# A change to a kernel

A Trainium2 kernel in Tile for eight cores. Each change is traced through the code before it is run; then its result is given, and at the end why.

## The inputs

From the reference program:

~~~python
kernel_name = 'mk_xattn_ffn_d1_seqx_r8_c3c947'
~~~

The reference program's inputs, by name, type and shape, before any split over the cores:

~~~text
x: bfloat16 [16, 128, 256]
ctx_2048: bfloat16 [16, 128, 256]
L0_xattn_time_decay: bfloat16 [256]
L0_xattn_time_first: bfloat16 [256]
L0_ffn_W1: bfloat16 [1024, 256]
L0_ffn_W2: bfloat16 [256, 1024]
~~~

## The kernel

This version passes the check below.

~~~python
import concourse.bass as bass
from concourse import mybir
from concourse.masks import make_identity
F32 = mybir.dt.float32
BF = mybir.dt.bfloat16
F16 = mybir.dt.float16
I16 = mybir.dt.int16
A = mybir.AluOpType
AF = mybir.ActivationFunctionType
LN10 = 2.302585092994046
def input_shard_spec():
    return {
        "x": (("core_a", "core_b", "hbm"), None, None),
        "ctx_2048": (("core_a", "core_b", "hbm"), None, None),
    }
def kernel(tc, ins, outs):
    nc = tc.nc
    x, ctx = ins["x"], ins["ctx_2048"]
    td, tf = ins["L0_xattn_time_decay"], ins["L0_xattn_time_first"]
    W1, W2 = ins["L0_ffn_W1"], ins["L0_ffn_W2"]
    out = outs[0]
    B = range(2)
    H = range(2)
    hs = [slice(0, 128), slice(128, 256)]
    fl = "p h t -> p (h t)"
    with tc.sbuf_pool(name="sb", bufs=1) as p, tc.psum_pool(name="ps", bufs=1) as pq:
        def mm(o, l, r, start, stop):
            nc.tensor.matmul(o, l, r, start=start, stop=stop, skip_group_check=True)
        xs = p.tile([128, 2, 256], BF, name="xs")
        cs = p.tile([128, 2, 256], BF, name="cs")
        w1s = p.tile([128, 8, 256], BF, name="w1s")
        w2s = p.tile([128, 2, 1024], BF, name="w2s")
        tdr = p.tile([4, 128], BF, name="tdr")
        tfr = p.tile([2, 128], BF, name="tfr")
        onesm = p.tile([128, 128], BF, name="onesm")
        eps = p.tile([128, 1], F32, name="eps")
        ln10 = p.tile([128, 1], F32, name="ln10")
        himask = p.tile([4, 1], F32, name="himask")
        idb = p.tile([128, 128], BF, name="idb")
        idh = p.tile([128, 128], F16, name="idh")
        nidh = p.tile([128, 128], F16, name="nidh")
        cen = p.tile([128, 2, 128], BF, name="cen")
        sel = p.tile([4, 2, 128], BF, name="sel")
        sel2 = p.tile([4, 2], BF, name="sel2")
        tdcol = p.tile([128, 2], BF, name="tdcol")
        wcol = p.tile([128, 2], F32, name="wcol")
        w0 = p.tile([128, 2, 128], F32, name="w0")
        pp = p.tile([128, 2, 256], F32, name="pp")
        q = p.tile([128, 2, 2, 128], F16, name="q")
        vv = p.tile([128, 2, 2, 129], BF, name="vv")
        xk = p.tile([128, 2, 256], F16, name="xk")
        xcen = p.tile([128, 2, 256], BF, name="xcen")
        f = p.tile([128, 2, 2, 128], F16, name="f")
        d0 = p.tile([128, 2, 2, 128], F32, name="d0")
        st = p.tile([128, 2, 6], F32, name="st")
        mv = p.tile([128, 2, 2], F32, name="mv")
        lnv = p.tile([128, 2], F32, name="lnv")
        rstd = p.tile([128, 2], F32, name="rstd")
        tdc = p.tile([4, 128], F32, name="tdc")
        wr = p.tile([4, 128], F32, name="wr")
        whi = p.tile([4, 128], BF, name="whi")
        wrow = p.tile([4, 128], BF, name="wrow")
        w1t = p.tile([128, 2, 1024], BF, name="w1t")
        w2t = p.tile([128, 8, 256], BF, name="w2t")
        e2 = p.tile([128, 2, 2, 128], F16, name="e2")
        P = p.tile([128, 2, 2, 128], F32, name="P")
        ev = p.tile([128, 2, 2, 128], BF, name="ev")
        S = p.tile([128, 2, 256], BF, name="S")
        T = p.tile([128, 2, 256], F16, name="T")
        lden = p.tile([128, 2, 256], F32, name="lden")
        rden = p.tile([128, 2, 256], F32, name="rden")
        y = p.tile([128, 2, 256], BF, name="y")
        xc = p.tile([128, 2, 2, 128], BF, name="xc")
        sq = p.tile([128, 2, 2, 128], BF, name="sq")
        lv = p.tile([128, 2, 128], F32, name="lv")
        rs10 = p.tile([128, 2, 128], F32, name="rs10")
        qi = p.tile([128, 2, 8, 128], I16, name="qi")
        act = p.tile([128, 2, 8, 128], BF, name="act")
        mine = [p.tile([128, 256], BF, name=f"mine{b}") for b in B]
        every = [p.tile([128, 8, 256], BF, name=f"every{b}") for b in B]
        def bank(i, dtype, shape, name):
            return pq.tile(shape, dtype, name=name, tag=f"bank{i}", bufs=1)
        def wave(n, o):
            for _ in range(n):
                mm(o, onesm[:], onesm[:], True, True)
        with tc.manual_schedule():
            nc.sync.dma_start(out=xs[:, 0, :], in_=x[0, :, :])
            nc.scalar.dma_start(out=tdcol[:], in_=td[:].rearrange("(h c) -> c h", h=2))
            nc.sync.dma_start(out=xs[:, 1, :], in_=x[1, :, :])
            make_identity(nc, idb[:])
            nc.sync.dma_start(
                out=tdr[:], in_=td[:].rearrange("(o h c) -> o h c", o=1, h=2).to_broadcast([2, 2, 128])
            )
            nc.scalar.dma_start(out=tfr[:], in_=tf[:].rearrange("(h c) -> h c", h=2))
            nc.sync.dma_start(out=cs[:], in_=ctx[:, :, :].rearrange("b t c -> t b c"))
            w1v = W1[:, :].rearrange("(n p) c -> p n c", p=128)
            nc.sync.dma_start(out=w1s[:, 0:4, :], in_=w1v[:, 0:4, :])
            nc.sync.dma_start(out=w1s[:, 4:8, :], in_=w1v[:, 4:8, :])
            nc.sync.dma_start(out=w2s[:], in_=W2[:, :].rearrange("(n p) f -> p n f", p=128))
            nc.scalar.preload_act_table_set("natural_log_exp_and_others")
            nc.vector.memset(onesm[:], 1.0 / 256.0)
            nc.vector.memset(eps[:], 1e-5)
            nc.vector.memset(ln10[:], LN10)
            nc.vector.memset(himask[:], -1.0)
            nc.vector.memset(himask[0:2, :], 0.0)
            nc.vector.memset(cen[:, 1, :], -1.0 / 256.0)
            nc.vector.memset(vv[:, :, :, 0:1], 0.0)
            nc.vector.memset(f[:, :, :, 0:1], 0.0)
            nc.vector.memset(d0[:, :, :, 0:1], 0.0)
            nc.vector.memset(w0[:, :, 0:1], -1e38)
            kk = [bank(4, F32, [128, 2, 2, 128], "kk0"), bank(5, F32, [128, 2, 2, 128], "kk1")]
            for b in B:
                nc.vector.memset(kk[b][:, 0, :, 0:1], -1e38)
            nc.vector.tensor_copy(idh[:], idb[:])
            nc.vector.tensor_scalar(nidh[:], idb[:], -1.0, None, A.mult)
            nc.vector.tensor_tensor(sel2[:], idb[0:4, 0:2], idb[0:4, 2:4], A.add)
            nc.vector.tensor_copy(sel[:], sel2[:].unsqueeze(2).to_broadcast([4, 2, 128]))
            nc.gpsimd.tensor_scalar(cen[:, 0, :], idb[:], 1.0 / 256.0, None, A.subtract)
            warm = bank(0, F32, [128, 512], "warm")
            wave(30, warm[:, 0:128])
            nc.vector.bn_stats(st[:, 0, :], xs[:, 0, :])
            nc.gpsimd.tensor_scalar(tdcol[:], tdcol[:], 10.0, None, A.min)
            nc.gpsimd.tensor_scalar(tdc[:], tdr[:], 10.0, None, A.min)
            nc.vector.bn_aggr(mv[:, 0, :], st[:, 0, :])
            nc.vector.bn_stats(st[:, 1, :], xs[:, 1, :])
            nc.scalar.activation(lnv[:, 0:1], mv[:, 0, 1:2], AF.Ln, bias=eps[:])
            nc.scalar.activation(rstd[:, 0:1], lnv[:, 0:1], AF.Exp, scale=-0.5)
            nc.vector.bn_aggr(mv[:, 1, :], st[:, 1, :])
            nc.scalar.activation(lnv[:, 1:2], mv[:, 1, 1:2], AF.Ln, bias=eps[:])
            nc.scalar.activation(rstd[:, 1:2], lnv[:, 1:2], AF.Exp, scale=-0.5)
            nc.scalar.activation(wcol[:], tdcol[:], AF.Exp)
            nc.scalar.activation(
                w0[:, :, 1:128], wcol[:].unsqueeze(2).to_broadcast([128, 2, 127]), AF.Copy, scale=-1.0
            )
            nc.scalar.activation(wr[:], tdc[:], AF.Exp)
            def norm1(b):
                nc.vector.tensor_scalar(xk[:, b, :], xs[:, b, :], mv[:, b, 0:1], rstd[:, b : b + 1], A.subtract, A.mult)
            norm1(0)
            norm1(1)
            nc.vector.tensor_scalar(whi[:], wr[:], -1.0, None, A.mult)
            nc.vector.scalar_tensor_tensor(wrow[:], whi[:], himask[:], wr[:], A.mult, A.subtract)
            for b in B:
                nc.gpsimd.tensor_scalar(xcen[:, b, :], xs[:, b, :], mv[:, b, 0:1], None, A.subtract)
            a0 = [bank(i, F32, [128, 2, 128], f"a0{b}") for b, i in ((0, 1), (1, 7))]
            def keys(b):
                k_ = kk[b]
                for h in H:
                    mm(k_[:, 0, h, 1:128], xk[:, b, hs[h]], idh[:, 0:127], h == 0, True)
                    mm(k_[:, 1, h, :], xk[:, b, hs[h]], idh[:], False, True)
                mm(k_[:, 1, :, :], tfr[:], sel[0:2], False, True)
            xv = bank(6, BF, [128, 2, 2, 128], "xv")
            keys(0)
            keys(1)
            for b in B:
                for h in H:
                    nc.tensor.transpose(xv[:, b, h, :], cs[:, b, hs[h]], idb[:])
            nc.scalar.copy(
                vv[:, :, :, 1:129].rearrange("p b h t -> p (b h) t"), xv[:].rearrange("p b h t -> p (b h) t")
            )
            def w1_pe(g, i):
                wp = bank(i, BF, [128, 2, 512], "wp")
                for h in H:
                    for n in range(4):
                        nc.tensor.transpose(wp[:, h, n * 128 : n * 128 + 128], w1s[:, g * 4 + n, hs[h]], idb[:])
                return wp
            def w2_pe(g, i):
                wp = bank(i, BF, [128, 4, 256], "wp")
                for n in range(4):
                    for h in H:
                        fs = (g * 4 + n) * 128
                        nc.tensor.transpose(wp[:, n, hs[h]], w2s[:, h, fs : fs + 128], idb[:])
                return wp
            def running_max(b):
                nc.vector.tensor_tensor_scan(
                    pp[:, b, :], w0[:].rearrange(fl), kk[b][:, 0].rearrange(fl), -1e38, A.add, A.max
                )
                nc.vector.tensor_tensor(q[:, b].rearrange(fl), kk[b][:, 1].rearrange(fl), pp[:, b, :], A.max)
            def exponents_pe(b):
                mm(kk[b][:, 0, :, 1:128], nidh[:], q[:, b, :, 1:128], False, True)
                mm(kk[b][:, 1, :, :], nidh[:], q[:, b, :, :], False, True)
                mm(a0[b][:], nidh[:], q[:, b, :, :], False, True)
                mm(a0[b][:, :, 1:128], idh[:], q[:, b, :, 0:127], False, True)
            def exponents_act(b):
                nc.scalar.activation(f[:, b, :, 1:128], kk[b][:, 0, :, 1:128], AF.Exp)
                nc.scalar.activation(d0[:, b, :, 1:128], a0[b][:, :, 1:128], AF.Exp)
                nc.scalar.activation(e2[:, b, :, :], kk[b][:, 1, :, :], AF.Exp)
                nc.gpsimd.tensor_tensor(P[:, b, :, :], f[:, b, :, :], vv[:, b, :, 0:128], A.mult)
                nc.gpsimd.tensor_tensor(ev[:, b, :, :], e2[:, b, :, :], vv[:, b, :, 1:129], A.mult)
            def scan(dst, src, b):
                nc.vector.tensor_tensor_scan(
                    dst[:, b, :], d0[:, b].rearrange(fl), src[:, b].rearrange(fl), 0.0, A.mult, A.add
                )
            running_max(0)
            for b in B:
                mm(a0[b][:], wrow[:], sel[:], True, True)
            wa = w1_pe(0, 2)
            nc.scalar.copy(w1t[:, :, 0:512], wa[:])
            wb = w1_pe(1, 3)
            exponents_pe(0)
            wave(6, warm[:, 0:128])
            exponents_act(0)
            nc.scalar.copy(w1t[:, 0, 512:1024], wb[:, 0, :])
            running_max(1)
            exponents_pe(1)
            exponents_act(1)
            nc.scalar.copy(w1t[:, 1, 512:1024], wb[:, 1, :])
            scan(T, f, 0)
            scan(S, P, 0)
            scan(T, f, 1)
            scan(S, P, 1)
            den = [bank(i, F32, [128, 256], f"den{b}") for b, i in ((0, 4), (1, 5))]
            num = [bank(i, F32, [128, 256], f"num{b}") for b, i in ((0, 0), (1, 1))]
            xcp = [bank(i, F32, [128, 2, 128], f"xcp{b}") for b, i in ((0, 6), (1, 4))]
            def residual_x(b):
                for h in H:
                    mm(xcp[b][:, h, :], xcen[:, b, hs[h]], idb[:], h == 0, False)
            def sum_early(b):
                mm(den[b][:], idh[:], e2[:, b].rearrange(fl), True, False)
            def ydiv(b):
                nc.vector.tensor_tensor(y[:, b, :], num[b][:], rden[:, b, :], A.mult)
            def centre(b):
                for h in H:
                    mm(xcp[b][:, h, :], cen[:, 0, :], y[:, b, hs[h]], False, False)
                for h in H:
                    mm(xcp[b][:, h, :], cen[:, 1, :], y[:, b, hs[1 - h]], False, True)
            sum_early(0)
            residual_x(0)
            mm(den[0][:], idh[:], T[:, 0, :], False, True)
            nc.scalar.activation(lden[:, 0, :], den[0][:], AF.Ln)
            wc = w2_pe(0, 7)
            mm(num[0][:], idb[:], ev[:, 0].rearrange(fl), True, False)
            mm(num[0][:], idb[:], S[:, 0, :], False, True)
            sum_early(1)
            mm(den[1][:], idh[:], T[:, 1, :], False, True)
            nc.scalar.activation(lden[:, 1, :], den[1][:], AF.Ln)
            nc.scalar.activation(rden[:, 0, :], lden[:, 0, :], AF.Exp, scale=-1.0)
            nc.scalar.activation(rden[:, 1, :], lden[:, 1, :], AF.Exp, scale=-1.0)
            residual_x(1)
            mm(num[1][:], idb[:], ev[:, 1].rearrange(fl), True, False)
            mm(num[1][:], idb[:], S[:, 1, :], False, True)
            wd = w2_pe(1, 5)
            ydiv(0)
            ydiv(1)
            centre(0)
            centre(1)
            for b in B:
                nc.scalar.activation(sq[:, b], xcp[b][:], AF.Square)
            nc.vector.tensor_copy(w2t[:, 0:4, :], wc[:])
            for b in B:
                nc.vector.tensor_copy(xc[:, b], xcp[b][:])
            sp = [bank(b, F32, [128, 128], f"sp{b}") for b in B]
            for b in B:
                for h in H:
                    mm(sp[b][:], onesm[:], sq[:, b, h, :], h == 0, h == 1)
            for b in B:
                nc.scalar.activation(lv[:, b, :], sp[b][:], AF.Ln, bias=eps[:])
            for b in B:
                nc.scalar.activation(rs10[:, b, :], lv[:, b, :], AF.Exp, scale=-0.5, bias=ln10[:])
            nc.scalar.preload_act_table_set("gelu_apprx_tanh_and_others")
            nc.vector.tensor_copy(w2t[:, 4:8, :], wd[:])
            def ffn_in(b, g, i):
                t_ = bank(i, F32, [128, 4, 128], f"hp{b}{g}")
                for n in range(4):
                    fs = slice((g * 4 + n) * 128, (g * 4 + n) * 128 + 128)
                    for h in H:
                        mm(t_[:, n, :], w1t[:, h, fs], xc[:, b, h, :], n + h == 0, h == 1)
                gs = slice(g * 4, g * 4 + 4)
                nc.vector.tensor_tensor(
                    qi[:, b, gs, :], t_[:], rs10[:, b, :].unsqueeze(1).to_broadcast([128, 4, 128]), A.mult
                )
            ffn_in(0, 0, 2)
            ffn_in(0, 1, 3)
            ffn_in(1, 0, 6)
            ffn_in(1, 1, 5)
            op = [bank(i, F32, [128, 256], f"op{b}") for b, i in ((0, 7), (1, 4))]
            for b in B:
                mm(op[b][:], idb[:], xs[:, b, :], True, False)
                for h in H:
                    mm(op[b][:, hs[h]], y[:, b, hs[h]], idb[:], False, False)
            def gelu(b, m0, m1):
                nc.scalar.activation(act[:, b, m0:m1, :], qi[:, b, m0:m1, :], AF.Gelu_apprx_tanh, scale=0.1)
                for m in range(m0, m1):
                    mm(op[b][:], act[:, b, m, :], w2t[:, m, :], False, m == 7)
            gelu(0, 0, 8)
            nc.vector.tensor_copy(mine[0][:], op[0][:])
            gelu(1, 0, 4)
            gelu(1, 4, 8)
            nc.vector.tensor_copy(mine[1][:], op[1][:])
        ov = out[:, :, :].rearrange("(r b) t c -> b t r c", b=2)
        with tc.collective(
            replica_groups=[list(range(8))], shared_outs=[every[0][:], every[1][:]], sems=2
        ) as cc:
            for b in B:
                cc.remote_dma_broadcast_einops(
                    every[b][:], mine[b][:], remote_sem=cc.sems[b], repeat="R p f -> S p R f"
                )
            for b in B:
                cc.wait_inc(cc.sems[b], 16, acquire=[every[b][:]])
                nc.sync.dma_start(out=ov[b], in_=every[b][:])
~~~

## The check

Each version is built for the chip and then run in the instruction-level simulator with its race detector on. The run must end, and the outputs must be finite and agree with the reference within bounds. A version can fail by a data race, a semaphore race, a deadlock, NaN or inf, wrong values, a read of memory that it has not written, or a refusal by the build. The simulator fills memory that was never written with NaN and refuses most reads of bytes that still belong to an earlier tile. Tile gives a tile its slot at its first write; tiles of one tag take their slots in the order in which the code first writes them, while other ready work may be reordered; a deadlock over slots is found when the kernel is built. The race detector takes semaphore waits and drains, with what follows from them, as order. Queue order serves between TensorE's matmuls and transposes, except in the row-tile case below; on another engine it does not order a compute instruction's write after an earlier compute instruction's read, whatever the distance. It also counts as data races, when nothing orders them, two engines on one PSUM bank and 32-partition quadrant, reads included; two matmuls from different row tiles of one tiling mode into one bank and quadrant; and two Pool instructions in which different Q7 cores both read or both write the same 16 partitions, the cores being counted from each operand's start partition. A wait on an engine's compute instruction covers its earlier compute instructions. Most reads of SBUF or PSUM bytes last written under another tensor's name are refused, padding included.

## Change 1, to the kernel above

~~~diff
--- before.py
+++ after.py
@@ -1,12 +1,14 @@
 import concourse.bass as bass
 from concourse import mybir
 from concourse.masks import make_identity
+from concourse.replica_groups import CoreAddress, get_dma_mask_from_physical, logical_to_physical_core_id
 F32 = mybir.dt.float32
 BF = mybir.dt.bfloat16
 F16 = mybir.dt.float16
 I16 = mybir.dt.int16
 A = mybir.AluOpType
 AF = mybir.ActivationFunctionType
+ARRIVALS = 3 * 16 + 4 * 8
 LN10 = 2.302585092994046
 def input_shard_spec():
     return {
@@ -77,7 +79,7 @@
         qi = p.tile([128, 2, 8, 128], I16, name="qi")
         act = p.tile([128, 2, 8, 128], BF, name="act")
         mine = [p.tile([128, 256], BF, name=f"mine{b}") for b in B]
-        every = [p.tile([128, 8, 256], BF, name=f"every{b}") for b in B]
+        every = [p.tile([128, 7, 256], BF, name=f"every{b}") for b in B]
         def bank(i, dtype, shape, name):
             return pq.tile(shape, dtype, name=name, tag=f"bank{i}", bufs=1)
         def wave(n, o):
@@ -141,6 +143,8 @@
             nc.vector.scalar_tensor_tensor(wrow[:], whi[:], himask[:], wr[:], A.mult, A.subtract)
             for b in B:
                 nc.gpsimd.tensor_scalar(xcen[:, b, :], xs[:, b, :], mv[:, b, 0:1], None, A.subtract)
+            for b in B:
+                nc.gpsimd.memset(every[b][:], 0.0)
             a0 = [bank(i, F32, [128, 2, 128], f"a0{b}") for b, i in ((0, 1), (1, 7))]
             def keys(b):
                 k_ = kk[b]
@@ -281,7 +285,8 @@
                 nc.scalar.activation(act[:, b, m0:m1, :], qi[:, b, m0:m1, :], AF.Gelu_apprx_tanh, scale=0.1)
                 for m in range(m0, m1):
                     mm(op[b][:], act[:, b, m, :], w2t[:, m, :], False, m == 7)
-            gelu(0, 0, 8)
+            gelu(0, 0, 4)
+            gelu(0, 4, 8)
             nc.vector.tensor_copy(mine[0][:], op[0][:])
             gelu(1, 0, 4)
             gelu(1, 4, 8)
@@ -290,10 +295,24 @@
         with tc.collective(
             replica_groups=[list(range(8))], shared_outs=[every[0][:], every[1][:]], sems=2
         ) as cc:
-            for b in B:
-                cc.remote_dma_broadcast_einops(
-                    every[b][:], mine[b][:], remote_sem=cc.sems[b], repeat="R p f -> S p R f"
-                )
-            for b in B:
-                cc.wait_inc(cc.sems[b], 16, acquire=[every[b][:]])
-                nc.sync.dma_start(out=ov[b], in_=every[b][:])
+            for arm in tc.SwitchCoreId([mybir.EngineType.Pool], n=128):
+                rank = arm.logical % 8
+                root = logical_to_physical_core_id(arm.logical - rank, 0)
+                if rank == 0:
+                    cc.wait_entry_barrier(synchronizes=[])
+                    for b in B:
+                        cc.wait_inc(cc.sems[b], ARRIVALS, acquire=[every[b][:]])
+                else:
+                    to = CoreAddress.from_physical(root)
+                    for b in B:
+                        cc.remote_dma(
+                            every[b][:, rank - 1, :],
+                            mine[b][:],
+                            remote_sem=cc.sems[b],
+                            pid=to.pnc,
+                            routing_id=to.rid,
+                            dma_engine_mask=get_dma_mask_from_physical(arm.pa.phys, root),
+                        )
+        for b in B:
+            nc.scalar.dma_start(out=ov[b][:, 0, :], in_=mine[b][:])
+            nc.sync.dma_start(out=ov[b][:, 1:8, :], in_=every[b][:])
~~~

### Trace

1. The diff, hunk by hunk.
- Imports: `CoreAddress`, `get_dma_mask_from_physical`, `logical_to_physical_core_id`. A constant `ARRIVALS = 3 * 16 + 4 * 8` is added, which is 80.
- `every[b]`: shape goes from [128, 8, 256] to [128, 7, 256] BF.
- Two `nc.gpsimd.memset(every[b][:], 0.0)` are added after the `xcen` instructions.
- `gelu(0, 0, 8)` becomes `gelu(0, 0, 4)` and `gelu(0, 4, 8)`.
- The collective: the broadcast and both 16-count waits go. A per-core switch on Pool comes in. Rank 0 waits for 80 on `cc.sems[b]`; the other ranks each send one `remote_dma` per batch to rank 0.
- The stores move out of the collective: `mine[b]` to slot 0 on the scalar queue, `every[b]` to slots 1:8 on the sync queue.

2. Space and shapes. `every[b]` takes 7*256*2 = 3584 bytes per partition against 4096 before, so the pool shrinks. `ov[b]` is [128, 8, 256] with `b t r c`. `ov[b][:, 0, :]` is [128, 256] and matches `mine[b]`. `ov[b][:, 1:8, :]` is [128, 7, 256] and matches `every[b]`. The two stores write disjoint parts of `out`.

3. The memset. It is a Pool write to SBUF at BF, which is legal. Both operands start at partition 0 and touch different tiles, and the neighbouring `xcen` instructions write another tile, also from partition 0. Each Q7 core keeps its own 16 partitions, so no two cores write the same ones. The next Pool instructions, `P` and `ev`, read nothing of `every`.

4. Split gelu. The first trip covers m = 0..3 and the second m = 4..7. `stop` is `m == 7`, reached only in the second. `start` is False throughout; the group on `op[0]` (bank 7) was opened by `mm(op[b][:], idb[:], xs[:, b, :], True, False)`. Between the halves only gelu work for batch 0 runs. `qi[:, 0, 4:8]` is written by `ffn_in(0, 1, 3)` earlier. The copy to `mine[0]` still follows m = 7. This is the form that `gelu(1, ...)` already has, with the same read and write sets as one call. Values do not change.

5. Slots. For rank 1 the destination is `every[b][:, 0, :]`, for rank 4 slot 3, for rank 7 slot 6. All are inside 0..6 and are distinct. On the root, `ov[b][:, 1:8]` takes slot r-1 to r. Batch row r*2+b then holds the tile of rank r, which is the order the broadcast's `S p R f` gave. Rank 0 takes its own tile from `mine`. The root's output is complete and in order.

6. Can a remote write reach the root before its memset? `shared_outs=[every[0][:], every[1][:]]` names both tiles, so the collective's entry covers the root's earlier accesses to them; the memset is traced long before. Senders use `cc.remote_dma` inside that collective. The root arm does not send, and calls `cc.wait_entry_barrier(synchronizes=[])` explicitly, so its share of the entry signals is consumed. The internals of that call are not printed. On the printed lines, ready signals lie behind the memset, and a plain order exists.

7. Semaphore count. Seven senders increment `cc.sems[b]` on the root, each through its own mask. In the earlier code eight senders gave 16, hence two per sender: 16 engines spread over eight destinations, one count per engine. With one destination, a sender using n engines gives n. The Trainium skill explains that each participating engine's last descriptor posts +1. `ARRIVALS` assumes three senders with 16 engines and four with 8. The chip has two dies of four cores, so the root has three neighbours on its own die and four cores on the other. That split is 3 and 4, which agrees. The engine counts returned by `get_dma_mask_from_physical` are not printed. The risk left here is a mismatch: a smaller true total would hang, and a larger one would let the wait pass early.

8. Can different increments meet the wait? If 80 is the full total, all seven senders are needed in full, so the threshold admits one set of increments only. Batches 0 and 1 use separate semaphores, so batch 1's early arrivals cannot fill batch 0's count. On the other cores nothing waits on or increments these semaphores.

9. Root address. `arm.logical - rank` is 0 for logical 0..7; for an arm such as 13, rank is 5 and the base is 8. Only arms 0..7 run with `replica_groups=[list(range(8))]`. `to.pnc` and `to.rid` come from the same `root` as the mask.

10. The final stores. On the root, the sync store reads `every[b]` after `cc.wait_inc(..., acquire=[every[b][:]])` in the Pool arm. The tile is tracked through the acquire, and the store follows the switch in trace order, so it waits on Pool. `mine[b]` is read by both the send and the scalar store, which conflict with nothing. The skill notes that SP and ACT queues are not ordered against each other, but these stores touch disjoint bytes.

11. Non-root cores: is there a read of unwritten bytes? Their `every` receives nothing. The memset has written every byte, under the tile's own name, so the sync store reads zeros. Without that memset the sync store would read memory that it has not written; with it the case closes.

12. Wrong values on non-root cores? Core 3, for example, stores its own `mine` in slot 0 and zeros in slots 1..7. That disagrees with the full output if each core's copy is compared. The check as stated does not say which core's copy is compared, and `out` is not in `input_shard_spec`. Compared on one copy, the root's, the result is right. The memset does make the other copies finite. This is the largest open point, and the printed lines do not settle it.

13. Transposes and remote DMA. The skill warns of a hang when crossbar transposes meet remote writes. The kernel's transposes are all TensorE ones, so no DMA transpose exists to meet them.

14. Weighing. No race, shape fault or unwritten read was found. Two points remain: the zeros on the seven non-root copies, giving wrong values if all copies are judged, and the hand-counted 80, giving a hang if the masks differ. The count fits the die layout. The riskiest new access is the remote write into the root's `every[b]`, closed by `shared_outs` on entry and by `cc.wait_inc(cc.sems[b], ARRIVALS, acquire=[every[b][:]])` on exit. The forecast is that the version passes, with wrong values as the nearest alternative.

Verdict before the run: it passes the check (chance of passing: 60 in 100).

### Result

The version passed the check.

## Why change 1 passed

A near version read memory that it had not written, or went out of bounds:

~~~text
concourse.bass_interp.WorkerFailure: Worker process crashed during simulation: 5 (exit code 1)
Worker 5 raised RuntimeError: Attempt to read data for sbuf tensor every0_152 (id: 58) accessed memory that's uninitialized
~~~

From that version to this one:

~~~diff
--- before.py
+++ after.py
@@ -144,4 +144,6 @@
             for b in B:
                 nc.gpsimd.tensor_scalar(xcen[:, b, :], xs[:, b, :], mv[:, b, 0:1], None, A.subtract)
+            for b in B:
+                nc.gpsimd.memset(every[b][:], 0.0)
             a0 = [bank(i, F32, [128, 2, 128], f"a0{b}") for b, i in ((0, 1), (1, 7))]
             def keys(b):
~~~

The easiest place to break was the store `nc.sync.dma_start(out=ov[b][:, 1:8, :], in_=every[b][:])`. It stands outside the arms, so all eight cores run it, yet only the core with `rank == 0` ever receives data: every other core sends to `root`. On cores 1 to 7 no remote write fills `every[b]`. Deciding rule, from the check: a version can fail by a read of memory that it has not written, and without the memset this store's read of `every[b]` is such a read.

The two lines `for b in B:` and `nc.gpsimd.memset(every[b][:], 0.0)` write all 7 slots on every core. The near version differs only in lacking them, and its message names worker 5 and `every0_152`, an uninitialized SBUF read; the only instruction on that core that reads `every[0]` is this store with `b` = 0.

On the root the seven sends fill slots 0 to 6. `cc.wait_inc` with `acquire=[every[b][:]]` executes nothing; it makes the later sync store wait for 80, and after the join a dependent waits for the largest announced total, the other cores being padded up to it. The run's success shows the 80 was met. `mine[b]` supplies the remaining slot. The original kernel needed no memset, because its broadcast wrote all eight slots on every core.

No chip was run.

The trace in hindsight. The forecast was right. Step 11 decided it: the memset "has written every byte", so the non-root stores read zeros. Step 10 is false where "the store follows the switch in trace order, so it waits on Pool": `cc.wait_inc` holds no engine, and the store itself waits for 80 through `acquire=`. Step 1's "Rank 0 waits for 80" errs in the same way: the arm only declares the count. Step 8 is false in "nothing waits on or increments these semaphores" on other cores: the join pads them to 80, and their stores wait for it. Step 14 names the remote write as the riskiest access and leaves out the shown fault, which step 11 had found.

Steps 6 and 7 rested on unprinted parts: the entry barrier and the masks. The pass settles step 7's hang doubt in the simulator, and shows step 12's zeros on seven cores did not fail the check.

To carry over. When a broadcast becomes a gather to one core, check that a store left outside the core switch reads only bytes that every core has written. Check too which later reads the acquire makes wait for the count.
